# Five graph passes over one adjacency matrix: two aggregations, three attentions

A Trainium2 kernel in raw Bass, and a series of changes to it. Each change is traced through the code, then its result is given.

The two `BANK`-wide halves of `R` in `rows_out` make `QC` 1024, so `S` is 8, `T` is 32, `Q` is 4 and the graph has 4096 nodes. Each pass runs quarter by quarter: for each of the 32 tiles, TensorE multiplies eight 128-column blocks of the tile by a row of `G` and accumulates in the three banks of `acc`. In the first pass `layer0` loads tiles of `adj_t` into `stream0`, or into `ring` for the last quarter, and VectorE's `masks` turns each tile into bytes of `mask`. The three attention passes build their tiles in `E` from `R`, the scores and `mask`; the last pass loads tiles of `adj` into `stream3`. Counting semaphores order the engines and the DMAs: `slot_used`, `e_used` and `deep_used` rise for tiles 0 to 30 of a quarter, `acc_summed` for tile 31, and `mask_made` for every mask tile.

## The inputs

The reference program's inputs, by name, type and shape:

~~~text
x: float32 [4096, 128]
adj: float32 [4096, 4096]
L0_gnn_t: float32 [1]
L0_gnn_alpha: float32 [1]
L0_gnn_W: float32 [128, 128]
L0_gnn_b: float32 [128]
L1_gnn_ff0_w: float32 [2, 128, 128]
L1_gnn_ff1_w: float32 [2, 128, 128]
L1_gnn_attn_w: float32 [2, 256]
L1_gnn_g1: float32 [128]
L1_gnn_b1: float32 [128]
L1_gnn_g2: float32 [128]
L1_gnn_b2: float32 [128]
L2_gnn_cmt_weight: float32 [4096]
L2_gnn_W: float32 [128, 128]
L2_gnn_a: float32 [256]
~~~

## The kernel

This version passes the check below. Parts that the changes do not touch are left out, as marked.

~~~python
from contextlib import ExitStack
import concourse.bass as bass
from concourse import mybir
P = 128
ALU = mybir.AluOpType
ACT = mybir.ActivationFunctionType
F32 = mybir.dt.float32
U8 = mybir.dt.uint8
AX_X = mybir.AxisListType.X
EPS = 1e-5
class Steps:
    def __init__(self, eng, sem):
        self.eng, self.sem, self.done, self.extra = eng, sem, 0, None
    def mark(self, ins):
        ins.then_inc(self.sem, 1)
        self.done += 1
    def wait(self):
        self.eng.wait_ge(self.sem, self.done if self.extra is None else self.extra + self.done)
    def then(self, ins):
        self.mark(ins)
        self.wait()
    def enter(self, turn, per_turn):
        self.start, self.per_turn, self.extra = self.done, per_turn, turn * per_turn
    def leave(self, turns):
        assert self.done - self.start == self.per_turn, (self.done - self.start, self.per_turn)
        self.done, self.extra = self.start + self.per_turn * turns, None
def graph_layers(nc, x, adj, adj_t, diag, alpha, w0_t, bias0, ff0, ff0_t, ff1_t, attn, g1, b1, g2, b2,
                 w2, w2_t, a2, out, inputs1):
    N, D = x.shape
    T = N // P
    Q = 4
    S = T // Q
    QC = S * P
    DW = D + 1
    PW = D + 4
    HEADS = 2
    BANK = 512
    NB = (S + 2) // 3
    STREAM = 4
    DEEP = 8
    EB = 3
    WEIGHTS = 15
    WARM = 38
    with ExitStack() as ctx:
        def sb(name, shape, dt=F32):
            return ctx.enter_context(nc.sbuf_tensor(name, shape, dt))
        def sem(name):
            return ctx.enter_context(nc.semaphore(name))
        mask = sb("mask", [P, T * N], U8)
        X = sb("X", [P, T, D])
        G = sb("G", [P, 2, T, DW])
        ring = sb("ring", [P, 5, QC])
        U = sb("U", [P, S * DW])
        V = sb("V", [P, S, D])
# ... lines 55 to 71 left out
        R = ring[:, 0, :]
        E = [ring[:, 1 + i, :] for i in range(EB)]
# ... lines 74 to 97 left out
        acc = ctx.enter_context(nc.psum_tensor("acc", [P, NB, BANK], F32))
        turn = ctx.enter_context(nc.psum_tensor("turn", [P, 2 * BANK], F32))
        mix = ctx.enter_context(nc.psum_tensor("mix", [P, NB, BANK], F32))
# ... lines 101 to 103 left out
        SLOPE = {1: 0.01, 2: 0.01, 3: 0.2}
        rank = {1: score1[:, :, 0], 2: score1[:, :, 1], 3: score2[:, :, 0]}
        row = {1: score1[:, :, 2], 2: score1[:, :, 3], 3: score2[:, :, 1]}
        EARLY = T - S
        early_top = {1: 1, 3: 4}
        late_top = {1: 2, 2: 3, 3: 5}
        kept_rows = {1: 2, 2: 6, 3: 11}
        fixes = {1: 1, 3: 2}
        x_first, rest_normal = sem("x_first"), sem("rest_normal")
        x_loaded = [sem(f"x_loaded{q}") for q in range(Q)]
        w0_loaded, weights_loaded, w2_loaded = sem("w0_loaded"), sem("weights_loaded"), sem("w2_loaded")
        saved, back, stored = sem("saved"), sem("back"), sem("stored")
        last_made = sem("last_made")
        slot_loaded = [sem(f"slot_loaded{i}") for i in range(STREAM)]
        deep_loaded = [sem(f"deep_loaded{i}") for i in range(DEEP)]
        first_loaded = [sem(f"first_loaded{i}") for i in range(DEEP)]
        consts_made, ident_zero, dve_step = sem("consts_made"), sem("ident_zero"), sem("dve_step")
        qv_summed, qv_placed, qv2_placed = sem("qv_summed"), sem("qv_placed"), sem("qv2_placed")
        f_var, f_dev, f_scale, f_norm = sem("f_var"), sem("f_dev"), sem("f_scale"), sem("f_norm")
        f2_var, f2_dev, f2_scale, f2_in = sem("f2_var"), sem("f2_dev"), sem("f2_scale"), sem("f2_in")
        f_turned, f_wide, f_projected, f_placed = sem("f_turned"), sem("f_wide"), sem("f_projected"), sem("f_placed")
        top_placed, top_spread, bias_made, row_shifted = sem("top_placed"), sem("top_spread"), sem("bias_made"), sem("row_shifted")
        rq_shifted, fix_made = sem("rq_shifted"), sem("fix_made")
        v_made, w_made, r_made = sem("v_made"), sem("w_made"), sem("r_made")
        g_scaled = [sem(f"g_scaled{part}") for part in range(Q)]
        half_summed, mean_ready, mean_spread, mean_kept = sem("half_summed"), sem("mean_ready"), sem("mean_spread"), sem("mean_kept")
        fall_made, fold_made, fixed_v, fixed_w = sem("fall_made"), sem("fold_made"), sem("fixed_v"), sem("fixed_w")
        acc_paused = [sem(f"acc_paused{b}") for b in range(NB - 1)]
        acc_scaled = sem("acc_scaled")
        rq_ready, rows_spread, rows_kept = sem("rq_ready"), sem("rows_spread"), sem("rows_kept")
        mask_made, slot_used, e_made, e_used, deep_used = sem("mask_made"), sem("slot_used"), sem("e_made"), sem("e_used"), sem("deep_used")
        acc_summed = [sem(f"acc_summed{b}") for b in range(NB)]
        acc_taken = sem("acc_taken")
        own_made = sem("own_made")
# ... lines 138 to 142 left out
        block = ctx.enter_context(nc.Block())
        def fixed(v):
            return isinstance(v, int)
        def span(t, start, n):
            return t[:, start:start + n] if fixed(start) else t[:, bass.ds(start, n)]
        def blocks(t, q, n=S, at=0):
            return span(t, q * S + at, n)
        def width(b):
            return min(3, S - 3 * b)
        def last_of(q):
            return fixed(q) and q == Q - 1
        def tile0(q, k):
            return ring[:, k % STREAM, :] if last_of(q) else stream0[:, k % DEEP, :]
        def loaded0(q, k):
            if last_of(q):
                return slot_loaded[k % STREAM], (k // STREAM + 1) * 16
            return first_loaded[k % DEEP], (q * (T // DEEP) + k // DEEP + 1) * 16
        def quarters(eng, first, last, body, steps=None, per_turn=0):
            with eng.Fori(first, last + 1) as q:
                if steps:
                    steps.enter(q - first if first else q, per_turn)
                body(q)
            if steps:
                steps.leave(last + 1 - first)
        def wait(eng, signal, count):
            if not fixed(count) or count > 0:
                eng.wait_ge(signal, count)
        @block.sync
        def _(sp):
            def load_x(t, n, loaded):
                sp.dma_start(X[:, t:t + n, :], x[t * P:(t + n) * P, :].rearrange("(s p) d -> p s d", p=P)).then_inc(loaded, 16)
            def stream(src, slots, loaded, used, h, q, some=range(T)):
                L = len(loaded)
                for k in some:
                    if k >= L:
                        sp.wait_ge(used, q * (T - 1) + k - L + 1)
                    elif not fixed(q) and k == L - 1:
                        sp.wait_ge(acc_summed[NB - 1], q + h * Q)
                    elif not fixed(q):
                        sp.wait_ge(used, q * (T - 1) + k - L + 2)
                    sp.dma_start(slots(k % L), span(src[k * P:(k + 1) * P, :], q * QC, QC))\
                        .then_inc(loaded[k % L], 16)
            def layer0(q, some=range(T)):
                L = STREAM if last_of(q) else DEEP
                for k in some:
                    if k >= L:
                        sp.wait_ge(slot_used, q * (T - 1) + k - L + 1)
                        sp.wait_ge(mask_made, q * T + k - L + 1)
                    elif 0 < q < Q - 1:
                        if k == L - 1:
                            sp.wait_ge(acc_summed[NB - 1], q)
                        else:
                            sp.wait_ge(slot_used, q * (T - 1) + k - L + 2)
                        sp.wait_ge(mask_made, q * T + k - L + 1)
                    sp.dma_start(tile0(q, k), span(adj_t[k * P:(k + 1) * P, :], q * QC, QC)).then_inc(loaded0(q, k)[0], 16)
            def layer3(q):
                stream(adj, lambda s: stream3[:, s, :], deep_loaded, deep_used, 4, q)
            load_x(0, S // 2, x_first)
            load_x(S // 2, S // 2, x_loaded[0])
            sp.dma_start(w0T, w0_t).then_inc(w0_loaded, 16)
            layer0(0, range(2))
            load_x(S, S, x_loaded[1])
            layer0(0, range(2, STREAM))
            load_x(2 * S, S, x_loaded[2])
            load_x(3 * S, S, x_loaded[3])
            layer0(0, range(STREAM, T))
            for q in range(1, Q):
                layer0(q)
            sp.wait_ge(qv_summed, 1)
            sp.dma_start(proj2[:, 0:D], w2).then_inc(w2_loaded, 16)
            sp.wait_ge(saved, 16 * Q)
            def bring_back(q):
                if fixed(q):
                    sp.wait_ge(post_done, 2 * Q)
                else:
                    sp.wait_ge(f_turned, q + 3 * Q)
                sp.dma_start(V[:, :, :].rearrange("p s d -> p (s d)"), span(inputs1, q * QC, QC)).then_inc(back, 16)
            bring_back(0)
            quarters(sp, 1, Q - 1, bring_back)
            sp.wait_ge(e_made, 3 * Q * T)
            layer3(0)
            quarters(sp, 1, Q - 1, layer3)
            for b in range(NB):
                sp.wait_ge(last_made, b + 1)
                some = slice(3 * b, 3 * b + width(b))
                sp.dma_start(out.rearrange("(t p) d -> p t d", p=P)[:, (Q - 1) * S:, :][:, some, :], V[:, some, :])\
                    .then_inc(stored, 16)
            sp.wait_ge(stored, 16 * (Q - 1 + NB))
        @block.gpsimd
        def _(pool):
            nc.gpsimd.memset(ident[:, :], 0.0).then_inc(ident_zero, 1)
            pool.wait_ge(ident_zero, 1)
            nc.gpsimd.affine_select(out=ident[:, :], in_=ident[:, :], compare_op=ALU.not_equal, fill=1.0,
                                    base=0, pattern=[[-1, P]], channel_multiplier=1).then_inc(consts_made, 1)
            loads = [(bias0_b, bias0.partition_broadcast(P)), (alphac, alpha.partition_broadcast(P)),
                     (w2raw, w2_t), (attnc[:, 0:4], attn), (attnc[:, 4:6], a2), (dsub[:, :], diag),
                     (proj1[:, 0:D], ff0_t[0]), (ff0T1, ff0_t[1])]
            loads += [(ff0raw[h], ff0[h]) for h in range(HEADS)]
            loads += [(c, v.rearrange("(c o) -> c o", o=1)) for c, v in ((g1c, g1), (b1c, b1), (g2c, g2), (b2c, b2))]
            loads += [(ff1T[:, :, :], ff1_t.rearrange("h c o -> c h o"))]
            assert len(loads) == WEIGHTS
            for dst, src in loads:
                pool.dma_start(dst, src).then_inc(weights_loaded, 16)
        @block.tensor
        def _(pe):
            def products(n, k, lhs, g, done, fix):
                for s in range(S):
                    b = s // 3
                    if fix and k == EARLY and s % 3 == 0:
                        pe.wait_ge(acc_scaled, fix * NB - NB + b + 1)
                    if k == 0 and s % 3 == 0:
                        wait(pe, acc_taken, n * NB - NB + b + 1 if not (fixed(n) and n == 0) else 0)
                    mm = pe.matmul(acc[:, b, (s % 3) * DW:(s % 3) * DW + DW], lhs[:, s * P:(s + 1) * P], g,
                                   start=(k == 0 and s % 3 == 0), stop=(k == T - 1), skip_group_check=True)
                    if k == T - 1 and (s % 3 == 2 or s == S - 1):
                        mm.then_inc(acc_summed[b], 1)
                    elif s == S - 1:
                        mm.then_inc(done, 1)
                    elif fix and k == EARLY - 1 and s % 3 == 2:
                        mm.then_inc(acc_paused[b], 1)
            def spread(col, dst):
                return pe.transpose(dst, col.broadcast_to([P, P]), ident[:, :])
            def turn_v():
                for s in range(S):
                    mm = pe.transpose(turn[:, s * P:(s + 1) * P], V[:, s, :], ident[:, :])
                return mm
            def feed(p, weights, wide, spreads, posts):
                def turned():
                    pe.wait_ge(f_norm, p + 1)
                    if fixed(p) and p == 0:
                        pe.wait_ge(rest_normal, 1)
                    wait(pe, rows_kept, spreads)
                    turn_v().then_inc(f_turned, 1)
# ... lines 276 to 288 left out
                def turned():
                    pe.wait_ge(n_norm, j + 1)
                    pe.wait_ge(rows_kept, spreads)
                    turn_v().then_inc(n_turned, 1)
# ... lines 293 to 300 left out
            def spread_top(i):
                pe.wait_ge(top_placed, i)
                spread(top, one).then_inc(top_spread, 1)
            def spread_rows(m, feeds=0):
                wait(pe, f_wide, feeds)
                pe.wait_ge(rq_ready, m + 1)
                wait(pe, rows_kept, m)
                for s in range(S):
                    mm = spread(rq[:, s:s + 1], turn[:, s * P:(s + 1) * P])
                mm.then_inc(rows_spread, 1)
            def run(h, q, hooks):
                n = q + h * Q
                for k in range(T):
                    if h == 0:
                        pe.wait_ge(*loaded0(q, k))
                        if fixed(q) and q == 0 and k % S == 0:
                            pe.wait_ge(f_placed, k // S + 1)
                        lhs, used = tile0(q, k), slot_used
                    elif h == 4:
                        pe.wait_ge(deep_loaded[k % DEEP], (q * (T // DEEP) + k // DEEP + 1) * 16)
                        if fixed(q) and q == 0 and k % S == 0:
                            pe.wait_ge(f_norm, 4 * Q + k // S + 1)
                        lhs, used = stream3[:, k % DEEP, :], deep_used
                    else:
                        pe.wait_ge(e_made, (n - Q) * T + k + 1)
                        if fixed(q) and q == 0 and k % S == 0:
                            if h == 2:
                                pe.wait_ge(f_placed, 2 * Q + k // S + 1)
                            else:
                                pe.wait_ge(g_scaled[k // S], fixes[h])
                        lhs, used = E[k % EB], e_used
                        if k == 0 and h != 2 and not (fixed(q) and q == 0):
                            pe.wait_ge(fixed_v, fixes[h])
                    products(n, k, lhs, G[:, h % 2, k, :], used, fixes[h] if h in fixes and fixed(q) and q == 0 else 0)
                    if k in hooks:
                        hooks[k]()
# ... lines 337 to 343 left out
            def scores_behind_projections():
                pe.wait_ge(weights_loaded, 16 * WEIGHTS)
                pe.wait_ge(f_placed, Q)
                for h, raw in enumerate(ff0raw + [w2raw]):
                    mm = pe.matmul(one[:, 2 * h:2 * h + 2], raw, attnc[:, 2 * h:2 * h + 2], start=True, stop=True,
                                   skip_group_check=True)
                mm.then_inc(qv_summed, 1)
            run(0, 0, {2: own[1][0], 4: own[1][1], 10: own[2][0], 13: own[2][1], 18: own[3][0], 21: own[3][1],
                       28: scores_behind_projections})
            def stage0(q, more={}):
                turned, project = feed(Q + q - 1, proj1, PW, 0, q)
                run(0, q, {19: turned, 22: project} | more)
# ... lines 356 to 372 left out
            def stage2(q):
# ... lines 374 to 383 left out
                else:
                    hooks[27] = lambda: spread_rows(m, 0 if first else q + 3 * Q)
                run(2, q, hooks)
            stage2(0)
            pe.wait_ge(qv2_placed, 1)
            quarters(pe, 1, Q - 2, stage2)
            stage2(Q - 1)
            def spread_mean():
                pe.wait_ge(mean_ready, 1)
                pe.wait_ge(f_placed, 4 * Q)
                pe.matmul(mixed[:, 0:D], hmean.broadcast_to([P, P]), proj2[:, 0:D], start=True, stop=True)\
                    .then_inc(mean_spread, 1)
            rows_turned, apply = post1(2 * Q - 1, kept_rows[3] - 1, 4 * Q - 1)
            turned, project = feed(4 * Q - 1, proj2, D + 2, kept_rows[3] - 1, 3 * Q)
            run(3, 0, {8: rows_turned, 9: lambda: apply(1), 18: turned, 19: project,
                       20: lambda: spread_top(late_top[3]), 21: lambda: spread_rows(kept_rows[3] - 1), 26: spread_mean,
                       28: lambda: spread_rows(kept_rows[3])})
            def stage3(q):
                run(3, q, {28: lambda: spread_rows(q + kept_rows[3])})
            quarters(pe, 1, Q - 2, stage3)
            run(3, Q - 1, {})
            run(4, 0, {})
            quarters(pe, 1, Q - 1, lambda q: run(4, q, {}))
        @block.scalar
        def _(act):
            def settle():
                act.copy(seen, ident[:, 0:1])
            def ready(func):
                act.activation(warm[func], ident[:, 0:1], func)
            def normalise(dst, src, mul, add, func, done, n=S):
                for s in range(n):
                    ins = act.activation(dst(s), src(s), func, bias=add(s), scale=mul(s))
                if done is not None:
                    ins.then_inc(done, 1)
            def local(t):
                return lambda s: t[:, s:s + 1]
            def of_v(s):
                return V[:, s, :]
            def deviation(got, n, done):
                act.wait_ge(got, n)
                act.activation(dev[:, :], var[:, :], ACT.Sqrt).then_inc(done, 1)
            def widen(got, n, done, scale_=None, bias_=None, halves=None):
                act.wait_ge(got, n)
                for c in range(2):
# ... lines 428 to 432 left out
                    else:
                        ins = act.copy(dst, src)
                ins.then_inc(done, 1)
            def feed(h, p, q, between=(), ahead=None):
                def of_x(s):
                    return blocks(X, q, 1, s)[:, 0, :]
                if h == 2:
                    act.wait_ge(rows_kept, 1)
                    def known(i):
                        return lambda s: blocks(norms[:, i, :], q, 1, s)
# ... lines 443 to 464 left out
                elif h == 3:
                    wait(act, half_summed, 0 if fixed(q) and q == 0 else q * 1)
                    widen(f_turned, p + 1, f_wide, halves=True)
                else:
# ... lines 469 to 488 left out
            def early_exponentials(h):
                s_ = SLOPE[h]
                act.wait_ge(bias_made, early_top[h])
                act.activation(G[:, h % 2, 0:EARLY, D], rank[h][:, 0:EARLY], ACT.Exp, bias=vbias, scale=s_).then_inc(v_made, 1)
                act.activation(rank[h][:, 0:EARLY], rank[h][:, 0:EARLY], ACT.Exp, bias=wbias, scale=1.0 - s_).then_inc(w_made, 1)
                act.wait_ge(rq_shifted, fixes[h])
                act.activation(rq[:, :], rq[:, :], ACT.Exp, scale=-(1.0 - s_)).then_inc(rq_ready, 1)
# ... lines 496 to 514 left out
            def scale_g(h, part):
                act.wait_ge(v_made, early_top[h])
                for j in range(part * S, (part + 1) * S):
                    g = G[:, h % 2, j, :]
                    ins = act.activation(g[:, 0:D], g[:, 0:D], ACT.Copy, scale=g[:, D:D + 1])
                ins.then_inc(g_scaled[part], 1)
# ... lines 521 to 528 left out
            def rows_columns(m, h, q):
                if fixed(q) and q == 0:
                    act.wait_ge(r_made, h)
                wait(act, rows_spread, m)
                act.copy(rq[:, :], blocks(row[h], q)).then_inc(rq_ready, 1)
            def rows_out():
                act.copy(R[:, 0:BANK], turn[:, 0:BANK])
                act.copy(R[:, BANK:2 * BANK], turn[:, BANK:2 * BANK]).then_inc(rows_kept, 1)
            def rows_copy(h, q):
                act.wait_ge(rows_spread, q + kept_rows[h])
                act.wait_ge(e_made, (q + (h - 1) * Q) * T)
                rows_out()
            def next_columns(h, q):
                rows_columns(q + kept_rows[h] - 1, h, q)
            def divide(i, lonely=None):
                act.wait_ge(inv_ready, i + 1)
                settle()
                if lonely is not None:
                    normalise(of_v, lambda s: lonely, local(zero), lambda s: 0.0, ACT.Copy, None)
                normalise(lambda s: U3[:, s, 0:D], lambda s: U3[:, s, 0:D], local(inv), lambda s: 0.0, ACT.Copy, divided)
                ready(ACT.Sqrt)
            def layer_input(q):
                settle()
                normalise(of_v, lambda s: blocks(X, q, 1, s)[:, 0, :],
                          lambda s: blocks(norms[:, 0, :], q, 1, s), lambda s: blocks(norms[:, 1, :], q, 1, s),
                          ACT.Relu, input_made)
                act.wait_ge(input_made, q + 1)
                act.dma_start(span(inputs1, q * QC, QC), V[:, :, :].rearrange("p s d -> p (s d)")).then_inc(saved, 16)
            def take(n):
                wait(act, post_done, n)
                for b in range(NB):
                    w = width(b) * DW
                    act.wait_ge(acc_summed[b], n + 1)
                    act.copy(U[:, b * 3 * DW:b * 3 * DW + w], acc[:, b, 0:w]).then_inc(acc_taken, 1)
            def post1(h, q, beside=()):
# ... lines 564 to 570 left out
                if h == 0:
                    act.wait_ge(saved, 16 * (q + 1) if fixed(q) else q * 16 + 16)
                    settle()
                normalise(of_v, lambda s: U3[:, s, 0:D], local(scale), local(shift), ACT.Identity, n_norm)
# ... lines 575 to 589 left out
            for q in range(Q):
                act.wait_ge(x_loaded[q], 16)
                feed(0, q, q)
            def post0(q):
                act.wait_ge(f_turned, q + Q)
                settle()
                act.activation(V[:, :, :], blocks(G[:, 0, :, :], q)[:, :, 0:D], ACT.Copy, scale=restc).then_inc(own_made, 1)
                take(q)
                divide(q)
            def stage0(q):
                post0(q - 1)
                act.wait_ge(post_done, q)
                feed(1, q - 1 + Q, q - 1)
            act.wait_ge(weights_loaded, 16 * WEIGHTS)
            act.wait_ge(qv_placed, 1)
            quarters(act, 1, Q - 1, stage0)
            early_exponentials(1)
            act.wait_ge(rows_spread, 1)
            act.wait_ge(slot_used, (Q - 1) * (T - 1) + T - STREAM + 1)
            act.wait_ge(mask_made, (Q - 1) * T + T - STREAM + 1)
            rows_out()
            post0(Q - 1)
            scale_g(1, 2)
            act.wait_ge(post_done, Q)
            feed(1, 2 * Q - 1, Q - 1, [lambda: ready(ACT.Exp)])
            late_rows(1)
            next_columns(1, 1)
            feed(2, 2 * Q, 0, [lambda: layer_input(0), lambda: rows_copy(1, 1)],
                 ahead=lambda: (put_right(1), exponentials(2)))
            def stage1(q, following):
                next_columns(*following)
                post1(0, q - 1)
                feed(2, q + 2 * Q, q, [lambda: layer_input(q), lambda: rows_copy(*following)])
            quarters(act, 1, Q - 2, lambda q: stage1(q, (1, q + 1)))
            stage1(Q - 1, (2, 0))
            next_columns(2, 1)
            post1(0, Q - 1)
            rows_copy(2, 1)
            def stage2(q, between, beside=()):
                post1(1, q - 1, beside)
                act.wait_ge(post_done, q + 2 * Q)
                feed(3, q - 1 + 3 * Q, q - 1, between)
            def stage2_rows(q):
                next_columns(2, q + 1)
                stage2(q, [lambda: rows_copy(2, q + 1)])
# ... lines 635 to 659 left out
            def store(q):
                take(q + 4 * Q)
                act.wait_ge(post_done, q + 4 * Q + 1)
                act.dma_start(span(out.rearrange("(t p) d -> p t d", p=P), q * S, S), V[:, :, :]).then_inc(stored, 16)
            quarters(act, 0, Q - 2, store)
            take(5 * Q - 1)
        @block.vector
        def _(dve):
# ... lines 668 to 672 left out
            def wide(t):
                return t[:, :].unsqueeze(2).broadcast_to([P, S, D])
            def statistics(src, made):
                def half():
                    for s in range(S // 2):
                        dve.bn_stats(stats[:, s, :], src(s))
                def rest():
# ... lines 680 to 687 left out
                    st.then(dve.tensor_scalar(squares, squares, 1.0 / D, EPS, ALU.mult, ALU.add))
                    dve.scalar_tensor_tensor(var[:, :], apart, 0.25, squares, ALU.mult, ALU.add).then_inc(made, 1)
                return [half, rest]
            def scales(got, n, done, keep=None):
                dve.wait_ge(got, n)
                st.then(dve.reciprocal(scale[:, :], dev[:, :]))
# ... lines 694 to 697 left out
                if keep is not None:
                    st.then(ins)
                    ins = dve.tensor_copy(blocks(norms[:, i + 1, :], q), shift[:, :])
                ins.then_inc(done, 1)
            def feed(h, p, q):
                c = p - Q + 1 if h > 2 else p + 1
                def first_scales():
                    wait(dve, f_norm, p)
                    scales(f_dev, c, f_scale, keep=(0, q) if h == 1 else None)
                def input_ready():
                    dve.wait_ge(f2_in, q + 1)
                def second_scales():
                    scales(f2_dev, q + 1, f2_scale, keep=(2, q))
                def halves():
                    dve.wait_ge(f_wide, p + 1)
                    wait(dve, half_summed, 0 if fixed(q) and q == 0 else q * 1)
                    dve.scalar_tensor_tensor(hmean, hpart[0], hpart[1], hmean, ALU.add, ALU.add).then_inc(half_summed, 1)
                steps = statistics(lambda s: blocks(X, q, 1, s)[:, 0, :], f_var) + [first_scales]
# ... lines 716 to 721 left out
            def of_v(s):
                return V[:, s, :]
            def early_of(h):
                def first():
                    dve.wait_ge(f_placed, (2 * Q if h == 1 else 4 * Q) - 1)
                    dve.reduce_max(top, rank[h][:, 0:EARLY], AX_X).then_inc(top_placed, 1)
# ... lines 728 to 736 left out
            def biases(h, largest):
                dve.tensor_scalar(vbias, largest, -SLOPE[h], None, ALU.mult)
                dve.tensor_scalar(wbias, largest, -(1.0 - SLOPE[h]), None, ALU.mult).then_inc(bias_made, 1)
            def top_of(h):
                late = h in fixes
                def first():
                    dve.wait_ge(f_placed, 2 * Q if h < 3 else 4 * Q)
                    dve.reduce_max(top, rank[h][:, EARLY if late else 0:T], AX_X).then_inc(top_placed, 1)
                def second():
# ... lines 746 to 748 left out
                    if late:
                        dve.wait_ge(fold_made, fixes[h] - 1) if fixes[h] > 1 else None
                    st.then(dve.reduce_max(bigc, one, AX_X))
                    if late:
# ... lines 753 to 764 left out
            def scale_sums(h):
                dve.wait_ge(fold_made, fixes[h])
                for b in range(NB):
# ... lines 768 to 773 left out
                    f = fold[:, 3 * b:3 * b + c].unsqueeze(2).broadcast_to([P, c, DW])
                    dve.tensor_tensor(sums, sums, f, ALU.mult).then_inc(acc_scaled, 1)
            def scale_g(h, part):
                if part == 0:
                    dve.wait_ge(v_made, early_top[h])
                elif part == Q - 1:
                    dve.wait_ge(v_made, late_top[h])
                gp = G[:, h % 2, part * S:(part + 1) * S, :]
                v = gp[:, :, D:D + 1].broadcast_to([P, S, D])
                dve.tensor_tensor(gp[:, :, 0:D], gp[:, :, 0:D], v, ALU.mult).then_inc(g_scaled[part], 1)
            def run(h, q, hooks):
                m = q + (h - 1) * Q
                early = fixed(q) and q == 0 and h in fixes
                dve.wait_ge(rows_kept, q + kept_rows[h] - (1 if early else 0))
                if early:
                    dve.wait_ge(w_made, early_top[h])
                elif fixed(q) and q == 0:
                    dve.wait_ge(w_made, late_top[h])
                elif h in fixes:
                    dve.wait_ge(fixed_w, fixes[h])
                for k in range(T):
                    if early and k == EARLY:
                        dve.wait_ge(rows_kept, kept_rows[h])
                        dve.wait_ge(w_made, late_top[h])
                    if k >= EB:
                        dve.wait_ge(e_used, m * (T - 1) + k - EB + 1)
                    elif fixed(q) and m == 0:
                        if k == 0:
                            dve.wait_ge(mask_made, Q * T)
                        if k < EB - 1:
                            dve.wait_ge(slot_used, Q * (T - 1) - 1 + k)
                        else:
                            dve.wait_ge(acc_summed[NB - 1], Q)
                    elif k == 0:
                        wait(dve, e_used, m * (T - 1))
                    elif k == 1:
                        dve.wait_ge(acc_summed[NB - 1], m + Q)
                    dve.scalar_tensor_tensor(E[k % EB], R, rank[h][:, k:k + 1], span(mask, (q * T + k) * QC, QC),
                                             ALU.max, ALU.mult).then_inc(e_made, 1)
                    if k in hooks:
                        hooks[k]()
            def diagonal(q, s):
                return span(mask, q * ((T + S) * QC) + s * (QC + P), P)
            def at(ks, steps):
                assert len(ks) == len(steps)
                return dict(zip(ks, steps))
            for i in range(2):
# ... lines 821 to 824 left out
            own[0][0]()
            dve.wait_ge(x_loaded[0], 16)
            own[0][1]()
            own[0][2]()
            dve.wait_ge(f_scale, 1)
            for s in range(S // 2, S):
                ins = dve.tensor_scalar(V[:, s, :], X[:, s, :], scale[:, s:s + 1], shift[:, s:s + 1], ALU.mult, ALU.add)
            st.then(ins)
            dve.tensor_scalar(V[:, S // 2:, :], V[:, S // 2:, :], 0.0, None, ALU.max).then_inc(rest_normal, 1)
            def own_feed(q):
                return [lambda: (dve.wait_ge(x_loaded[q], 16), own[q][0]())] + own[q][1:]
            def masks(q, hooks):
                if fixed(q) and q == Q - 1:
                    dve.wait_ge(acc_summed[NB - 1], Q - 1)
                    dve.wait_ge(mask_made, (Q - 1) * T)
                for k in range(T):
                    dve.wait_ge(*loaded0(q, k))
                    dve.tensor_scalar(span(mask, (q * T + k) * QC, QC), tile0(q, k), 0.0, None,
                                      ALU.is_gt).then_inc(mask_made, 1)
                    if k in hooks:
                        hooks[k]()
            def prepare():
                dve.wait_ge(weights_loaded, 16 * WEIGHTS)
                dve.tensor_scalar(restc, alphac, -1.0, 1.0, ALU.mult, ALU.add)
                st.mark(dve.tensor_scalar(dsub[:, :], dsub[:, :], 0.0, -1.0, ALU.is_gt, ALU.add))
                dve.wait_ge(qv_summed, 1)
                st.then(dve.tensor_copy(qv, one[:, 0:6]))
                for c, i in enumerate((1, 3, 0, 2)):
                    ins = dve.tensor_copy(proj1[:, D + c:D + c + 1], qv[:, i:i + 1])
                ins.then_inc(qv_placed, 1)
# ... lines 855 to 857 left out
            def post0(q):
                def divisors():
                    dve.wait_ge(acc_taken, (q + 1) * NB)
                    st.then(dve.tensor_scalar(inv[:, :], Ud, alphac, restc, ALU.mult, ALU.add))
                    st.then(dve.tensor_scalar(zero[:, :], inv[:, :], 0.0, None, ALU.is_equal))
                    st.then(dve.tensor_tensor(inv[:, :], inv[:, :], zero[:, :], ALU.add))
                    st.mark(dve.reciprocal(inv[:, :], inv[:, :]))
                    st.then(dve.tensor_scalar(zero[:, :], zero[:, :], -1.0, 1.0, ALU.mult, ALU.add))
                    st.mark(dve.tensor_tensor(inv[:, :], inv[:, :], zero[:, :], ALU.mult))
                def own_part():
                    st.wait()
                    dve.wait_ge(own_made, q + 1)
                    dve.scalar_tensor_tensor(Uf, Uf, alphac, V3, ALU.mult, ALU.add).then_inc(inv_ready, 1)
                def bias():
                    dve.wait_ge(divided, q + 1)
                    st.then(dve.tensor_tensor(Uf, Uf, bias0_b.unsqueeze(1).broadcast_to([P, S, D]), ALU.add))
                def add():
                    dve.scalar_tensor_tensor(blocks(X, q), Uf, 0.0, blocks(X, q), ALU.max, ALU.add)\
                        .then_inc(post_done, 1)
                    dve.wait_ge(post_done, q + 1)
                def self_loops():
                    dve.wait_ge(mask_made, (q + 1) * T)
                    for s in range(S):
                        ins = dve.tensor_tensor(diagonal(q, s), diagonal(q, s), ident[:, :], ALU.max)
                    st.mark(ins)
                return [divisors, own_part, bias, add, self_loops]
            def stage0(q, more={}):
                post, fed = post0(q - 1), feed(1, q - 1 + Q, q - 1)
                masks(q, at([2, 3, 5, 6, 18, 7, 8, 10, 12, 13, 15], post + fed) | more)
# ... lines 887 to 889 left out
            def post1(h, q):
                j = q + h * Q
                n = j + Q
                def divisors():
                    dve.wait_ge(acc_taken, (n + 1) * NB)
                    st.mark(dve.reciprocal(inv[:, :], Ud))
                def residual():
# ... lines 897 to 904 left out
                def scal():
                    if h == 0:
                        dve.wait_ge(f_norm, q + 2 * Q + 1)
                    else:
                        dve.wait_ge(f_norm, q + 3 * Q)
                    scales(n_dev, j + 1, n_scale)
# ... lines 911 to 926 left out
                def own_pattern():
                    dve.wait_ge(e_made, (n - Q + 1) * T)
                    for s in range(S):
                        ins = dve.scalar_tensor_tensor(diagonal(q, s), ident[:, :], blocks(dsub, q, 1, s),
                                                       diagonal(q, s), ALU.mult, ALU.add)
                    st.mark(ins)
                steps = [divisors, residual] + statistics(lambda s: U3[:, s, 0:D], n_var) + [scal, elu, add]
                return steps if h == 0 else steps + [own_pattern]
            def late_steps(h):
                first, second = top_of(h)
                return [lambda: (first(), second()), lambda: scale_g(h, Q - 1), lambda: scale_sums(h)]
# ... lines 938 to 945 left out
            def stage2(q, more={}):
                run(2, q, at([1, 4, 6, 8, 10, 16, 18, 13, 19, 21, 23, 28],
                             post1(1, q - 1) + feed(3, q - 1 + 3 * Q, q - 1)) | more)
# ... lines 949 to 951 left out
            def mean_of_all():
                dve.wait_ge(half_summed, Q)
                dve.tensor_scalar(hmean, hmean, 1.0 / N, None, ALU.mult).then_inc(mean_ready, 1)
            def keep_mean():
                dve.wait_ge(mean_spread, 1)
                dve.tensor_copy(mean2, mixed[:, 0:D]).then_inc(mean_kept, 1)
# ... lines 958 to 961 left out
            def post2(q):
                def divisors():
                    dve.wait_ge(acc_taken, (q + 3 * Q + 1) * NB)
                    st.then(dve.tensor_scalar(zero[:, :], Ud, 0.0, None, ALU.is_equal))
                    st.then(dve.tensor_tensor(inv[:, :], Ud, zero[:, :], ALU.add))
                    dve.reciprocal(inv[:, :], inv[:, :]).then_inc(inv_ready, 1)
                def sum_():
                    dve.wait_ge(divided, q + Q + 1)
                    st.then(dve.tensor_tensor(Uf, Uf, V3, ALU.add))
                def add():
                    dve.scalar_tensor_tensor(blocks(X, q), Uf, 0.0, blocks(X, q), ALU.max, ALU.add)\
                        .then_inc(post_done, 1)
                    dve.wait_ge(post_done, q + 3 * Q + 1)
                return [divisors, sum_, add]
            def stage3(q):
                run(3, q, at([1, 6, 8, 11, 14, 17], post2(q - 1) + feed(4, q - 1 + 4 * Q, q - 1)))
# ... lines 978 to 981 left out
            def post3(q):
                dve.wait_ge(acc_taken, (q + 4 * Q + 1) * NB)
                st.then(dve.tensor_scalar(zero[:, :], Ud, 0.0, None, ALU.is_equal))
                st.then(dve.tensor_tensor(inv[:, :], Ud, zero[:, :], ALU.add))
                st.then(dve.reciprocal(inv[:, :], inv[:, :]))
                st.then(dve.tensor_scalar(zero[:, :], zero[:, :], -1.0, 1.0, ALU.mult, ALU.add))
                st.then(dve.tensor_tensor(inv[:, :], inv[:, :], zero[:, :], ALU.mult))
                if not fixed(q):
                    dve.wait_ge(stored, q * 16)
                for s in range(S):
                    ins = dve.scalar_tensor_tensor(V[:, s, :], U3[:, s, 0:D], inv[:, s:s + 1], blocks(X, q, 1, s)[:, 0, :],
                                                   ALU.mult, ALU.add)
                ins.then_inc(post_done, 1)
            post3(0)
            quarters(dve, 1, Q - 2, post3, st, 5)
            dve.wait_ge(stored, (Q - 1) * 16)
            for b in range(NB):
                dve.wait_ge(acc_taken, (5 * Q - 1) * NB + b + 1)
                some = slice(3 * b, 3 * b + width(b))
                z, i = zero[:, some], inv[:, some]
                st.then(dve.tensor_scalar(z, U3[:, some, D], 0.0, None, ALU.is_equal))
                st.then(dve.tensor_tensor(i, U3[:, some, D], z, ALU.add))
                st.then(dve.reciprocal(i, i))
                st.then(dve.tensor_scalar(z, z, -1.0, 1.0, ALU.mult, ALU.add))
                st.then(dve.tensor_tensor(i, i, z, ALU.mult))
                for s in range(3 * b, 3 * b + width(b)):
                    ins = dve.scalar_tensor_tensor(V[:, s, :], U3[:, s, 0:D], inv[:, s:s + 1], X[:, (Q - 1) * S + s, :],
                                                   ALU.mult, ALU.add)
                ins.then_inc(last_made, 1)
def kernel(**inputs):
    import numpy as np
    import concourse.bacc as bacc
    from concourse.bass_utils import run_bass_kernel_spmd
    nc = bacc.Bacc("TRN2", target_bir_lowering=False, num_devices=1)
    g = {k: np.asarray(v) for k, v in inputs.items()}
    given = {
        "x": g["x"], "adj": g["adj"], "adj_t": g["adj"].T, "diag": g["adj"].diagonal().reshape(-1, P).T,
        "alpha": g["L0_gnn_alpha"],
        "w0_t": g["L0_gnn_W"].T, "bias0": g["L0_gnn_b"],
# ... lines 1021 to 1026 left out
    for name, a in given.items():
        a = np.ascontiguousarray(a)
        arrays[f"in_{name}"] = a
        args.append(nc.dram_tensor(f"in_{name}", a.shape, mybir.dt.from_np(a.dtype), kind="ExternalInput").ap())
    args.append(nc.dram_tensor("out_x", g["x"].shape, F32, kind="ExternalOutput").ap())
    args.append(nc.dram_tensor("inputs1", (P, g["x"].size // P), F32, kind="Internal").ap())
# ... lines 1033 to 1036 left out
~~~

## The check

Each version is built for the chip and then run in the instruction-level simulator with its race detector on. The run must end, and the outputs must be finite and agree with the reference within bounds. A version can fail by a data race (a PSUM bank conflict among them), a semaphore race, a deadlock, NaN or inf, wrong values, a read of memory that it has not written, or a refusal by the build. The simulator fills memory that was never written with NaN and refuses most reads of bytes that still belong to an earlier tile.

## Change 1, to the kernel above

~~~diff
--- before.py
+++ after.py
@@ -188,7 +188,7 @@
                     if k >= L:
                         sp.wait_ge(slot_used, q * (T - 1) + k - L + 1)
                         sp.wait_ge(mask_made, q * T + k - L + 1)
-                    elif 0 < q < Q - 1:
+                    elif not fixed(q):
                         if k == L - 1:
                             sp.wait_ge(acc_summed[NB - 1], q)
                         else:
@@ -206,8 +206,8 @@
             load_x(2 * S, S, x_loaded[2])
             load_x(3 * S, S, x_loaded[3])
             layer0(0, range(STREAM, T))
-            for q in range(1, Q):
-                layer0(q)
+            quarters(sp, 1, Q - 2, layer0)
+            layer0(Q - 1)
             sp.wait_ge(qv_summed, 1)
             sp.dma_start(proj2[:, 0:D], w2).then_inc(w2_loaded, 16)
             sp.wait_ge(saved, 16 * Q)
~~~

The change moves the middle quarters' `layer0` loads into a `quarters` loop, and `layer0` now picks the waits for their first loads by `not fixed(q)`. Two things are to be checked: whether the first `DEEP` loads of each loop turn into `stream0` follow the previous quarter's reads by matmuls and `masks`, and whether the first `STREAM` loads of `layer0(Q - 1)` into `ring` need no wait.

`quarters(sp, 1, Q - 2, layer0)` runs `q` = 1 and 2 as a loop value, which is not an int, so `elif not fixed(q):` is taken. For `k` = 0 to 6 it waits for `slot_used` at q·31 + k - 6. At `q` = 1, `k` = 0 that is 25: matmuls complete in order, so tile 24 of quarter 0, which sat in slot 0, has been read. For `k` = 7, tile 31 raises no `slot_used`, and `acc_summed[NB - 1]` at `q` covers it. `mask_made` at q·32 + k - 7 runs from 25 to 32 for `q` = 1, so `masks` has read tiles 24 to 31 as well. Each of the eight slots is free when its load issues.

`layer0(Q - 1)` has an int `q` = 3 and `L` = 4, so loads 0 to 3 into `ring` wait for nothing. The other printed writers of these slots come later: `rows_out` waits for `slot_used` at 122 and `mask_made` at 125, and `run` waits for `mask_made` at 128. Those counts need quarter 3's own tiles, so these four loads find no earlier reader, and the kernel above issues them without a wait too.

Verdict: it passes the check.

Result: the version passed the check.

## Change 2, to the kernel above

This one passes the check and is taken as given; some later changes start from it.

~~~diff
--- before.py
+++ after.py
@@ -37,7 +37,9 @@
     BANK = 512
     NB = (S + 2) // 3
     STREAM = 4
-    DEEP = 8
+    FIRST = 8
+    DEEP = 32
+    LATE = 2
     EB = 3
     WEIGHTS = 15
     WARM = 38
@@ -116,7 +118,7 @@
         last_made = sem("last_made")
         slot_loaded = [sem(f"slot_loaded{i}") for i in range(STREAM)]
         deep_loaded = [sem(f"deep_loaded{i}") for i in range(DEEP)]
-        first_loaded = [sem(f"first_loaded{i}") for i in range(DEEP)]
+        first_loaded = [sem(f"first_loaded{i}") for i in range(FIRST)]
         consts_made, ident_zero, dve_step = sem("consts_made"), sem("ident_zero"), sem("dve_step")
         qv_summed, qv_placed, qv2_placed = sem("qv_summed"), sem("qv_placed"), sem("qv2_placed")
         f_var, f_dev, f_scale, f_norm = sem("f_var"), sem("f_dev"), sem("f_scale"), sem("f_norm")
@@ -152,11 +154,11 @@
         def last_of(q):
             return fixed(q) and q == Q - 1
         def tile0(q, k):
-            return ring[:, k % STREAM, :] if last_of(q) else stream0[:, k % DEEP, :]
+            return ring[:, k % STREAM, :] if last_of(q) else stream0[:, k % FIRST, :]
         def loaded0(q, k):
             if last_of(q):
                 return slot_loaded[k % STREAM], (k // STREAM + 1) * 16
-            return first_loaded[k % DEEP], (q * (T // DEEP) + k // DEEP + 1) * 16
+            return first_loaded[k % FIRST], (q * (T // FIRST) + k // FIRST + 1) * 16
         def quarters(eng, first, last, body, steps=None, per_turn=0):
             with eng.Fori(first, last + 1) as q:
                 if steps:
@@ -171,19 +173,8 @@
         def _(sp):
             def load_x(t, n, loaded):
                 sp.dma_start(X[:, t:t + n, :], x[t * P:(t + n) * P, :].rearrange("(s p) d -> p s d", p=P)).then_inc(loaded, 16)
-            def stream(src, slots, loaded, used, h, q, some=range(T)):
-                L = len(loaded)
-                for k in some:
-                    if k >= L:
-                        sp.wait_ge(used, q * (T - 1) + k - L + 1)
-                    elif not fixed(q) and k == L - 1:
-                        sp.wait_ge(acc_summed[NB - 1], q + h * Q)
-                    elif not fixed(q):
-                        sp.wait_ge(used, q * (T - 1) + k - L + 2)
-                    sp.dma_start(slots(k % L), span(src[k * P:(k + 1) * P, :], q * QC, QC))\
-                        .then_inc(loaded[k % L], 16)
             def layer0(q, some=range(T)):
-                L = STREAM if last_of(q) else DEEP
+                L = STREAM if last_of(q) else FIRST
                 for k in some:
                     if k >= L:
                         sp.wait_ge(slot_used, q * (T - 1) + k - L + 1)
@@ -196,7 +187,13 @@
                         sp.wait_ge(mask_made, q * T + k - L + 1)
                     sp.dma_start(tile0(q, k), span(adj_t[k * P:(k + 1) * P, :], q * QC, QC)).then_inc(loaded0(q, k)[0], 16)
             def layer3(q):
-                stream(adj, lambda s: stream3[:, s, :], deep_loaded, deep_used, 4, q)
+                for k in range(T):
+                    if not fixed(q):
+                        if k == T - 1:
+                            sp.wait_ge(acc_summed[NB - 1], q + 4 * Q)
+                        else:
+                            sp.wait_ge(deep_used, (q - 1) * (T - 1) + k + 1)
+                    sp.dma_start(stream3[:, k, :], span(adj[k * P:(k + 1) * P, :], q * QC, QC)).then_inc(deep_loaded[k], 16)
             load_x(0, S // 2, x_first)
             load_x(S // 2, S // 2, x_loaded[0])
             sp.dma_start(w0T, w0_t).then_inc(w0_loaded, 16)
@@ -241,12 +238,13 @@
             loads += [(c, v.rearrange("(c o) -> c o", o=1)) for c, v in ((g1c, g1), (b1c, b1), (g2c, g2), (b2c, b2))]
             loads += [(ff1T[:, :, :], ff1_t.rearrange("h c o -> c h o"))]
             assert len(loads) == WEIGHTS
+            pool.wait_ge(x_loaded[1], 16)
             for dst, src in loads:
                 pool.dma_start(dst, src).then_inc(weights_loaded, 16)
         @block.tensor
         def _(pe):
-            def products(n, k, lhs, g, done, fix):
-                for s in range(S):
+            def products(n, k, lhs, g, done, fix, some=range(S)):
+                for s in some:
                     b = s // 3
                     if fix and k == EARLY and s % 3 == 0:
                         pe.wait_ge(acc_scaled, fix * NB - NB + b + 1)
@@ -606,7 +604,6 @@
             early_exponentials(1)
             act.wait_ge(rows_spread, 1)
             act.wait_ge(slot_used, (Q - 1) * (T - 1) + T - STREAM + 1)
-            act.wait_ge(mask_made, (Q - 1) * T + T - STREAM + 1)
             rows_out()
             post0(Q - 1)
             scale_g(1, 2)
@@ -999,11 +996,9 @@
                 dve.wait_ge(acc_taken, (5 * Q - 1) * NB + b + 1)
                 some = slice(3 * b, 3 * b + width(b))
                 z, i = zero[:, some], inv[:, some]
-                st.then(dve.tensor_scalar(z, U3[:, some, D], 0.0, None, ALU.is_equal))
-                st.then(dve.tensor_tensor(i, U3[:, some, D], z, ALU.add))
-                st.then(dve.reciprocal(i, i))
-                st.then(dve.tensor_scalar(z, z, -1.0, 1.0, ALU.mult, ALU.add))
-                st.then(dve.tensor_tensor(i, i, z, ALU.mult))
+                st.then(dve.scalar_tensor_tensor(z, U3[:, some, D], 0.0, U3[:, some, D], ALU.is_equal, ALU.add))
+                st.then(dve.reciprocal(z, z))
+                st.then(dve.scalar_tensor_tensor(i, U3[:, some, D], 0.0, z, ALU.not_equal, ALU.mult))
                 for s in range(3 * b, 3 * b + width(b)):
                     ins = dve.scalar_tensor_tensor(V[:, s, :], U3[:, s, 0:D], inv[:, s:s + 1], X[:, (Q - 1) * S + s, :],
                                                    ALU.mult, ALU.add)
~~~

## Change 3, on top of change 2

~~~diff
--- before.py
+++ after.py
@@ -401,7 +401,11 @@
             quarters(pe, 1, Q - 2, stage3)
             run(3, Q - 1, {})
             run(4, 0, {})
-            quarters(pe, 1, Q - 1, lambda q: run(4, q, {}))
+            quarters(pe, 1, Q - 2, lambda q: run(4, q, {}))
+            for some in (range(3 * LATE), range(3 * LATE, S)):
+                for k in range(T):
+                    pe.wait_ge(deep_loaded[k], Q * 16)
+                    products(5 * Q - 1, k, stream3[:, k, :], G[:, 0, k, :], deep_used, 0, some)
         @block.scalar
         def _(act):
             def settle():
@@ -604,6 +608,7 @@
             early_exponentials(1)
             act.wait_ge(rows_spread, 1)
             act.wait_ge(slot_used, (Q - 1) * (T - 1) + T - STREAM + 1)
+            act.wait_ge(mask_made, (Q - 1) * T + T - STREAM + 1)
             rows_out()
             post0(Q - 1)
             scale_g(1, 2)
@@ -831,12 +836,9 @@
             def own_feed(q):
                 return [lambda: (dve.wait_ge(x_loaded[q], 16), own[q][0]())] + own[q][1:]
             def masks(q, hooks):
-                if fixed(q) and q == Q - 1:
-                    dve.wait_ge(acc_summed[NB - 1], Q - 1)
-                    dve.wait_ge(mask_made, (Q - 1) * T)
                 for k in range(T):
-                    dve.wait_ge(*loaded0(q, k))
-                    dve.tensor_scalar(span(mask, (q * T + k) * QC, QC), tile0(q, k), 0.0, None,
+                    dve.wait_ge(slot_loaded[k % STREAM], (q * (T // STREAM) + k // STREAM + 1) * 16)
+                    dve.tensor_scalar(span(mask, q * QC + k * N, QC), ring[:, k % STREAM, :], 0.0, None,
                                       ALU.is_gt).then_inc(mask_made, 1)
                     if k in hooks:
                         hooks[k]()
@@ -996,9 +998,11 @@
                 dve.wait_ge(acc_taken, (5 * Q - 1) * NB + b + 1)
                 some = slice(3 * b, 3 * b + width(b))
                 z, i = zero[:, some], inv[:, some]
-                st.then(dve.scalar_tensor_tensor(z, U3[:, some, D], 0.0, U3[:, some, D], ALU.is_equal, ALU.add))
-                st.then(dve.reciprocal(z, z))
-                st.then(dve.scalar_tensor_tensor(i, U3[:, some, D], 0.0, z, ALU.not_equal, ALU.mult))
+                st.then(dve.tensor_scalar(z, U3[:, some, D], 0.0, None, ALU.is_equal))
+                st.then(dve.tensor_tensor(i, U3[:, some, D], z, ALU.add))
+                st.then(dve.reciprocal(i, i))
+                st.then(dve.tensor_scalar(z, z, -1.0, 1.0, ALU.mult, ALU.add))
+                st.then(dve.tensor_tensor(i, i, z, ALU.mult))
                 for s in range(3 * b, 3 * b + width(b)):
                     ins = dve.scalar_tensor_tensor(V[:, s, :], U3[:, s, 0:D], inv[:, s:s + 1], X[:, (Q - 1) * S + s, :],
                                                    ALU.mult, ALU.add)
~~~

The change splits the last layer's final quarter into two passes, restores a `mask_made` wait and the longer divisor steps, and rewrites `masks` to use `slot_loaded`, `ring` and another `mask` offset. Two things are to be checked: whether `masks` waits on the semaphore and reads the buffer that `layer0` fills in each quarter, and whether its `mask` offsets match those that `run` and `diagonal` read.

`masks` now waits on `slot_loaded[k % STREAM]` and reads `ring` in all four quarters. `layer0` still writes `tile0(q, k)` and increments `loaded0(q, k)[0]`, which are `stream0` and `first_loaded` for quarters 0 to 2. Only `layer0(3)`, the last turn of `for q in range(1, Q):`, increments `slot_loaded`.

In quarter 0 the sync queue issues loads 0 to 7. At `k` = 8, with `L` = 8, `sp.wait_ge(mask_made, q * T + k - L + 1)` asks for 1. Only `masks` raises `mask_made`, and its first instruction waits for `slot_loaded[0]` at 16 while that semaphore is 0. The increment it needs comes from the first load of quarter 3, which stands behind the parked wait on the same sync queue. The circle is closed, and the run cannot end.

The offset `q * QC + k * N` is a second fault: tile 1 of quarter 0 would go to byte 4096, while `run` reads byte 1024 and `diagonal` starts that block at 1152. It would give wrong values, but no mask tile is ever written, so the deadlock is met first.

Verdict: it deadlocks.

Result: the version deadlocked.

~~~text
DeadlockException: Deadlock detected!
simulate(): machine quiescent with 64 timeline(s) still parked — deadlock:
  core 0 I-10463: parked on SemWait { wait: SyncWait { sync_type: semaphore, id: 96, ant_name: Some("barrier_Pool_Activation_PE_DVE_SP_gather"), wait_mode: sem_ge_imm, wait_value: Some(4), wait_reg: None }, receive_overhead_ns: 8 }
  core 0 I-5749: parked on SemWait { wait: SyncWait { sync_type: semaphore, id: 163, ant_name: Some("f_var"), wait_mode: sem_ge_imm, wait_value: Some(2), wait_reg: None }, receive_overhead_ns: 8 }
  core 0 I-5751: parked on DeviceAcquire { device: Engine { engine: Activation, component: WAIT_STAGE }, role: OTHER, parts: DeviceParts { mask: 65535, mode: 0 } }
[cut]
~~~

## Change 4, on top of change 2

~~~diff
--- before.py
+++ after.py
@@ -401,7 +401,11 @@
             quarters(pe, 1, Q - 2, stage3)
             run(3, Q - 1, {})
             run(4, 0, {})
-            quarters(pe, 1, Q - 1, lambda q: run(4, q, {}))
+            quarters(pe, 1, Q - 2, lambda q: run(4, q, {}))
+            for some in (range(3 * LATE), range(3 * LATE, S)):
+                for k in range(T):
+                    pe.wait_ge(deep_loaded[k], Q * 16)
+                    products(5 * Q - 1, k, stream3[:, k, :], G[:, 0, k, :], deep_used, 0, some)
         @block.scalar
         def _(act):
             def settle():
@@ -604,6 +608,7 @@
             early_exponentials(1)
             act.wait_ge(rows_spread, 1)
             act.wait_ge(slot_used, (Q - 1) * (T - 1) + T - STREAM + 1)
+            act.wait_ge(mask_made, (Q - 1) * T + T - STREAM + 1)
             rows_out()
             post0(Q - 1)
             scale_g(1, 2)
~~~

The change runs the last layer's final quarter as two passes over the tiles, one per group of `acc` banks, and restores a `mask_made` wait before `rows_out`. Two things are to be checked: whether each `acc` bank gets its start, its `acc_taken` wait and its `acc_summed` increment exactly once in its pass, and whether all `T` tiles in `stream3` stay intact until the second pass has read them.

`NB` is 3 and block `s` belongs to bank `s // 3`, so banks 0, 1 and 2 hold blocks 0-2, 3-5 and 6-7. With `LATE` = 2 the passes cover blocks 0-5 and 6-7, so no bank is split. At `k` = 0, blocks 0, 3 and 6 start their banks after `acc_taken` reaches 19·3 - 3 + b + 1 = 55 + b: 54 from the first eighteen takes, plus bank `b` of `take(18)`. At `k` = 31, blocks 2, 5 and 7 raise `acc_summed[b]` to 20, which `take(19)` awaits. Each happens once. A start clears the written-bits of one 2 KiB bank (the Trainium skill, "PSUM — Partial Sum Buffer"), so pass two leaves banks 0 and 1 intact.

`DEEP` = 32 gives each tile its own slot. `deep_loaded[k]` at `Q * 16` = 64 is its fourth load, and `layer3` issues no fifth, so both passes read the same bytes. Quarter 3's loads wait for `deep_used` up to 2·31 + 31 = 93 and `acc_summed[2]` at 19; quarters 0 to 2 supply both, without the new passes.

The restored wait, which the first kernel has at the same place, asks for 125 of 128 `mask_made` increments, the last read of slot 0.

Verdict: it passes the check.

Result: the version passed the check.

## Change 5, on top of change 1

~~~diff
--- before.py
+++ after.py
@@ -798,8 +798,6 @@
                     if k >= EB:
                         dve.wait_ge(e_used, m * (T - 1) + k - EB + 1)
                     elif fixed(q) and m == 0:
-                        if k == 0:
-                            dve.wait_ge(mask_made, Q * T)
                         if k < EB - 1:
                             dve.wait_ge(slot_used, Q * (T - 1) - 1 + k)
                         else:
~~~

The change removes the vector engine's wait for `mask_made` to reach `Q * T` before the first `E` tile of layer 1's first quarter. Two things are to be checked: whether the writes of the first `E` tiles are still ordered after the last reads of those `ring` slots by `masks`, and whether the `mask` bytes that `run` reads are known to be written by then.

`E[0]` is `ring` slot 1. In quarter 3 `masks` reads slot `k % STREAM`, so its last read of slot 1 is tile 29, which brings `mask_made` to 96 + 30 = 126. Before writing `E[0]`, VectorE waits for `slot_used` at 4·31 - 1 = 123, which covers the matmuls through tile 29 and not the read of that tile by `masks`. Its wait for `rows_kept` at 1 follows `rows_out`, and ScalarE entered that after `mask_made` reached 125, which is tile 28. `w_made` is raised earlier in ScalarE's program.

So the printed waits cover `masks` up to tile 28, one short of the read of slot 1, and the write of `E[0]` races with it. On the chip the VectorE queue is strict FIFO and the reads of tiles 30 and 31 stand between; the Trainium skill, "VectorE: DVE Perf Modes", finds one intervening operation enough even for a read after a write. The check still asks for a wait.

`run(1, 0)` reads `mask` at `k * QC`, all in quarter 0. `masks(Q - 1)` waited for `mask_made` at 96, so those 32 tiles are written.

Verdict: it fails with a data race.

Result: the version failed with a data race.

~~~text
RaceCondition: Single-core race (core 0)
WRITE(ring) without proper synchronization with prior op READ(ring) which is DVE instruction #379, but this WRITE is only synchronized with DVE instructions through #378.
Prior Instruction I-8093 : DVE TensorScalarPtr wait:S[slot_loaded1]>=128 out=[dt.uint8@mask_set+128000:[[131072, 128], [1, 1024]]] in=[dt.float32@ring_set+1024:[[5120, 128], [1, 1024]], 0] op0=AluOpType.is_gt reverse0=False op1=AluOpType.bypass reverse1=False apply_transpose=False is_tensor_scalar_addr=False is_scalar_tensor_tensor=False is_tensor_tensor_scan=False negate_second_output=False  update:S[mask_made]++1
[cut]
~~~
